# A change to a kernel

A Trainium2 kernel in raw Bass for eight cores. Each change is traced through the code before it is run; then its result is given, and at the end why.

## The inputs

From the reference program:

~~~python
kernel_name = 'mk_sandwich_d1_jaxref_1024_ee7b4f'
~~~

The reference program's inputs, by name, type and shape, before any split over the cores:

~~~text
L0_attn_x: float32 [8, 2048, 1024]
L0_attn_wq: float32 [1024, 1024]
L0_attn_wk: float32 [1024, 1024]
L0_attn_wv: float32 [1024, 1024]
L0_attn_wgq: float32 [1024, 512]
L0_attn_wgk: float32 [1024, 512]
L0_attn_wgv: float32 [1024, 512]
L0_attn_r_out_w: float32 [512, 1024]
L0_attn_gate_local_w: float32 [16, 64]
L0_attn_gate_remote_w: float32 [16, 64]
L0_attn_w_out: float32 [1024, 1024]
L0_ffn_packed_weight: int32 [262144]
L0_ffn_weight_scale: float32 [1]
L0_ffn_bias: float32 [1024]
~~~

## The kernel

This version passes the check below. Parts that the changes do not touch are left out, as marked.

~~~python
import contextlib
import numpy as np
import concourse.bass as bass
import concourse.mybir as mybir
from concourse.bass_utils import run_bass_kernel_spmd
from concourse.alu_op_type import AluOpType as OP
F32 = mybir.dt.float32
BF16 = mybir.dt.bfloat16
I32 = mybir.dt.int32
AF = mybir.ActivationFunctionType
AX = mybir.AxisListType.X
S = 2048
D = 1024
NT = 16
ND = 4
NSLOT = NT * ND
NEG = -1.0e30
MAGIC = 12582912.0
NUNIT = 24
def projection(i):
    return i if i < 8 else i + 4
class Count:
    def __init__(self, sem):
        self.sem = sem
        self.n = 0
    def inc(self, instr):
        self.n += 1
        instr.then_inc(self.sem, 1)
        return self.n
def build_program():
    nc = bass.Bass("TRN2", target_bir_lowering=False, detect_race_conditions=False)
    def hbm_in(name, shape, dt=F32):
        return nc.dram_tensor(name, shape, dt, kind="ExternalInput").ap()
# ... lines 34 to 51 left out
    y_h = nc.dram_tensor("y", [S, D], F32, kind="ExternalOutput").ap()
    def scratch(name, shape):
        return nc.dram_tensor(name, shape, F32, kind="Internal").ap()
# ... lines 55 to 61 left out
    sb = lambda name, shape, dt=F32: es.enter_context(nc.sbuf_tensor(name, shape, dt))
    sem = lambda name: es.enter_context(nc.semaphore(name))
    def generation(*tensors):
        with contextlib.ExitStack() as g:
            return [g.enter_context(nc.sbuf_tensor(*t)) for t in tensors]
    def region(name, size, *generations):
        out = [generation(*g) for g in generations]
        sb(name, [128, size])
        return out
    with es:
# ... lines 72 to 92 left out
        k_ring, v_ring, q_ring = (kr0, kr1, kr2, kr3), (vr0, vr1, vr2, vr3), (qr0, qr1)
        v_diff, Pb, PT, P2 = (vd0, vd1), (Pb0, Pb1), (PTa, PTb), (P2a, P2b)
# ... lines 95 to 132 left out
        xs, mix, remg, z = (xs0, xs1), (mx0, mx1), (rm0, rm1), (z0, z1)
# ... lines 134 to 138 left out
        ppS = es.enter_context(nc.psum_tensor("ppS", [128, 4, 512], F32))
        psum = [ppS[:, i] for i in range(4)]
        psum += [es.enter_context(nc.psum_tensor(f"pp{i}", [128, 512], F32))[:] for i in range(4, 8)]
# ... lines 142 to 173 left out
        p_sc, p_pt, p_pv, p_w = sem("p_sc"), sem("p_pt"), sem("p_pv"), sem("p_w")
# ... lines 175 to 188 left out
        v_nm, v_p2, v_r, v_mix = sem("v_nm"), sem("v_p2"), sem("v_r"), sem("v_mix")
# ... lines 190 to 194 left out
        def width(bk):
            return 64 * (bk + 1)
        def off(bk):
            return 32 if bk < 7 else 0
        def chunks(bk):
            return [min(128, width(bk) - 128 * c) for c in range((bk + 2) // 2)]
        def sync_program(E):
            def load_x(t):
                if t >= 4:
                    E.wait_ge(v_h, t - 3)
                E.dma_start(out=x_ring[t % 4][:], in_=x_h[128 * t:128 * (t + 1), :]
                            ).then_inc(d_x[t % 4], 16)
            def load_w(i, right):
                m, slot = i % 4, i % 2
                if i >= 2:
                    E.wait_ge(p_3 if right else p_2, projection(i - 2) + 1)
                    E.wait_ge(g_t, 4 * (i - 2) + 4)
                    if i < 6:
                        E.wait_ge(v_gr2 if right else v_gl, i - 1)
                E.dma_start(out=w_raw[slot][:, 2 * right:2 * right + 2],
                            in_=(wk_h if i // 4 % 2 else wq_h)[m][:, 2 * right:2 * right + 2
                                                                   ].rearrange(
                                "p c (k n) -> p c k n", n=128)
                            ).then_inc((d_wr if right else d_wl)[slot], 16)
            def load_vB(n, t):
                E.dma_start(out=t[:], in_=wv_h[n]).then_inc(d_vB[n], 16)
# ... lines 221 to 277 left out
            def load_pk(i):
                if i:
                    E.wait_ge(v_pk, 4 * i)
                E.dma_start(out=pk0[:], in_=packed_h[:, 2 * i:2 * i + 2]).then_inc(d_pk, 16)
# ... lines 282 to 288 left out
            def load_wout(k):
                if k == 0:
                    E.wait_ge(p_m, 8)
                E.dma_start(out=(wo_b if k >= 4 else wo_a)[:, k % 4], in_=wout_h[:, k]
                            ).then_inc(d_wo, 16)
            def load_k(T):
                E.dma_start(out=k_ring[T % 4][:], in_=k_d[T]).then_inc(d_k[T % 4], 16)
            def load_v(T):
                E.dma_start(out=v_ring[T % 4][:], in_=v_d[T]).then_inc(d_v[T % 4], 16)
            def load_q(T):
                E.dma_start(out=q_ring[T % 2][:], in_=q_d[T]).then_inc(d_q[T % 2], 16)
            def load_rem(T):
                E.dma_start(out=remg[T % 2][:], in_=rem_d[T]).then_inc(d_rm[T % 2], 16)
            def load_xs(T):
                E.dma_start(out=xs[T % 2][:], in_=x_h[128 * T:128 * (T + 1), :]
                            ).then_inc(d_xs[T % 2], 16)
            def store_rem(bk):
                for mp in range(4):
                    n = 4 * bk + mp
                    E.wait_ge(v_rm, n + 1)
                    E.dma_start(out=rem_d[2 * bk:2 * bk + 2, :, 256 * mp:256 * (mp + 1)
                                          ].rearrange("t p n -> p t n"),
                                in_=rst[n % 2][:]).then_inc(d_rs[n % 2], 16)
            def spread_gates(bk):
                E.wait_ge(a_grT, 2 * bk + 2)
                E.dma_start(out=gr_d[2 * bk:2 * bk + 2].rearrange("t h n -> h t n"),
                            in_=grT[bk % 2][:]).then_inc(d_gr[bk % 2], 16)
                E.wait_ge(d_gr[bk % 2], 16 * (bk // 2 + 1))
                if bk >= 2:
                    E.wait_ge(v_rm, 4 * (bk - 1))
                for hp in range(2):
                    E.dma_start(out=grb[bk % 2][64 * hp:64 * hp + 64],
                                in_=bass.AP(gr_d.tensor, 4096 * bk + 1024 * hp,
                                            [[0, 64], [2048, 2], [1, 1024]])
                                ).then_inc(d_grb[bk % 2], 16)
# ... lines 324 to 344 left out
                    load_q(1)
            E.wait_ge(p_lsc, 16)
            for i in range(2):
                E.wait_ge(d_rs[i], 16 * 4)
            load_rem(0)
            load_rem(1)
            store_rem(6)
            store_rem(7)
            for i in range(2):
                E.wait_ge(d_rs[i], 16 * 16)
            E.wait_ge(p_r, 32)
            load_xs(0)
            load_xs(1)
            def store_y(f):
                E.wait_ge(g_y, f + 1)
                E.dma_start(out=y_h[128 * f:128 * (f + 1), :], in_=yo[f % 2][:]
                            ).then_inc(d_y[f % 2], 16)
            for T in range(2, NT):
                E.wait_ge(p_sc, 4 * ND * (T - 1))
                if T >= 3:
                    load_k(T)
                load_q(T)
                if T >= 3:
                    E.wait_ge(p_pv, ND * (T - 1))
                    if T >= 4:
                        E.wait_ge(g_vd, T - 3)
                    load_v(T)
                E.wait_ge(v_mix, 2 * (T - 1))
                load_rem(T)
                if T >= 3:
                    E.wait_ge(v_y1, T - 2)
                    load_xs(T - 1)
                if T >= 6:
                    store_y(T - 6)
            for f in range(NT - 6, NT):
                if f == NT - 6:
                    E.wait_ge(v_y1, NT - 2)
                    load_xs(NT - 1)
                store_y(f)
            for i in range(2):
                E.wait_ge(d_y[i], 16 * 8)
        def tensor_program(E):
            def transpose_h(t):
                E.wait_ge(v_h, t + 1)
                if t:
                    E.wait_ge(a_hT, 2 * t)
                for half in range(2):
                    for r in range(4):
                        c = 4 * half + r
                        i = E.matmul(psum[6 + half][:, 128 * r:128 * (r + 1)],
                                     h_tm[t % 2][:, 128 * c:128 * (c + 1)], ident[:],
                                     is_transpose=True, start=True, stop=True)
                    i.then_inc(p_hT, 1)
            def factors(u, p):
                P, r = divmod(u, 12)
                block = lambda tb, kh: hfm[:, 2 * P + tb, 4 * kh:4 * kh + 4]
                a = {1: block(0, 0), 2: block(0, 1), 3: h_sum[3], 4: block(1, 1), 5: h_sum[0], 6: h_sum[1],
                     7: h_sum[2]}[p]
                if r >= 8:
                    return a, {1: vB11, 2: vB21, 3: vB22, 4: v_sum[3], 5: v_sum[0], 6: v_sum[1],
                               7: v_sum[2]}[p]
                raw, total = w_raw[r % 2], w_sum[r % 2]
                return a, {1: raw[:, 0], 2: raw[:, 1], 3: raw[:, 3], 4: total[:, 3],
                           5: total[:, 0], 6: total[:, 1], 7: total[:, 2]}[p]
            def wait_weights(u, p):
                P, r = divmod(u, 12)
                if p in (5, 6, 7, 3):
                    E.wait_ge({5: v_s1, 6: g_s2, 7: v_s3, 3: g_s4}[p], 4 * P + 4)
# ... lines 413 to 419 left out
                if p in (1, 2):
                    E.wait_ge(d_wl[i % 2], 16 * (i // 2 + 1))
                elif p == 3:
                    E.wait_ge(d_wr[i % 2], 16 * (i // 2 + 1))
                else:
                    E.wait_ge(g_t, 4 * i + {5: 1, 6: 2, 7: 3, 4: 4}[p])
            def product(u, p, bank, start, done):
# ... lines 427 to 429 left out
                for k in range(4):
                    if r >= 8:
                        j = r - 8
                        i = E.matmul(bank, a[:, k, 128 * j:128 * (j + 1)], b[:, k],
                                     start=start and k == 0, stop=(k == 3),
                                     skip_group_check=True)
                    else:
                        i = E.matmul(bank, b[:, k], a[:, k], start=start and k == 0,
                                     stop=(k == 3), skip_group_check=True)
                i.then_inc(done, 1)
            def piece(u, p, bank, j, done):
                a, b = factors(u, p)
                cols = slice(128 * j, 128 * (j + 1))
                for k in range(4):
                    i = E.matmul(bank[:, cols], b[:, k], a[:, k, cols], start=(j == 0 and k == 0),
                                 stop=(j == 3 and k == 3), skip_group_check=True)
                if j == 3:
                    i.then_inc(done, 1)
            def bank_x(u):
                return psum[(0, 1, 5)[u % 3]]
            def bank_y(u):
                return psum[2 + u % 2]
            def bank_z(u):
                return psum[3 if u == 1 else 4]
            def product_1(u):
                if u >= 3:
                    E.wait_ge(a_c21, u - 2)
                product(u, 1, bank_x(u), True, p_1)
            def product_2(u):
                E.wait_ge(v_c11, u)
                product(u, 2, bank_z(u), True, p_2)
            def product_3(u):
                E.wait_ge(v_c22, u + 1)
                product(u, 3, bank_y(u), False, p_3)
            def product_4(u):
                E.wait_ge(a_u3, u + 1)
                product(u, 4, bank_x(u), False, p_4)
            def product_5(u):
                if u >= 2:
                    E.wait_ge(v_c12, u - 1)
                elif u == 1:
                    E.wait_ge(v_c11, 2)
                product(u, 5, bank_y(u), True, p_5)
            def product_6(u):
                E.wait_ge(a_u1, u + 1)
                product(u, 6, bank_x(u), False, p_6)
            def product_7(u):
                E.wait_ge(a_u2, u + 1)
                product(u, 7, bank_x(u), False, p_7)
# ... lines 479 to 509 left out
            def latents():
                E.wait_ge(d_wg, 32)
                E.wait_ge(v_pool, 16)
                E.wait_ge(a_hT, 32)
                for bank, w in ((6, wgk_s), (7, wgv_s)):
                    for c in range(4):
                        for k in range(8):
                            i = E.matmul(psum[bank][:, 64 * c:64 * c + 64],
                                         w[:, k, 128 * c:128 * (c + 1)], pooled[:, k],
                                         start=(k == 0), stop=(k == 7))
                    i.then_inc(p_gkv, 1)
            def fold():
                E.wait_ge(d_wm, 32)
                E.wait_ge(a_gkv, 4)
                for ib in range(8):
                    if ib >= 2:
                        E.wait_ge(a_m, ib - 1)
                    for c in range(4):
                        i = E.matmul(psum[6 + ib % 2][:, 128 * c:128 * (c + 1)],
                                     wgqT_s[:, c, 128 * ib:128 * (ib + 1)], gkbd[:, c],
                                     start=True, stop=True)
                    i.then_inc(p_m, 1)
            def folded_values(c):
                for half in range(2):
                    n = 2 * c + half
                    if n == 0:
                        E.wait_ge(a_gkv, 4)
                    if n >= 2:
                        E.wait_ge(a_gp, n - 1)
                    E.matmul(psum[6 + n % 2], gvbd[:, c], rout_s[:, c, 512 * half:512 * (half + 1)],
                             start=True, stop=True).then_inc(p_gp, 1)
            for n in range(NUNIT):
                step(n)
# ... lines 543 to 564 left out
            def transpose_latents(t):
                bk = t // 2
                E.wait_ge(v_lp, t + 1)
                if t:
                    E.wait_ge(a_lpT, t)
                for c, rows in enumerate(chunks(bk)):
                    i = E.matmul(psum[5][0:rows, 128 * c:128 * (c + 1)],
                                 lp[t % 2][:, 128 * c:128 * c + rows], ident[:],
                                 is_transpose=True, start=True, stop=True)
                i.then_inc(p_lpT, 1)
                E.wait_ge(v_gr, t + 1)
                if t:
                    E.wait_ge(a_grT, t)
                E.matmul(psum[3][0:16, 0:128], gr_tm[:], ident[:],
                         is_transpose=True, start=True, stop=True).then_inc(p_grT, 1)
            def remote(bk, mp):
                n = 4 * bk + mp
# ... lines 582 to 585 left out
                bank = psum[6 + n % 2]
                rows = chunks(bk)
                for ml in range(2):
                    out = bank[:].rearrange("p (t m n) -> p t m n", t=2, m=2)[:, :, ml]
                    for c, r in enumerate(rows):
                        m = 2 * mp + ml
                        i = E.matmul(out, Gp[0:r, c, 128 * m:128 * (m + 1)], lpT[bk % 2][0:r, c],
                                     start=(c == 0), stop=(c == len(rows) - 1))
                i.then_inc(p_r, 1)
            E.wait_ge(a_m, 8)
# ... lines 596 to 615 left out
            def scores(d):
                t, q = divmod(d, ND)
                if d:
                    E.wait_ge(a_exp, 4 * d)
                else:
                    E.wait_ge(a_gp, 8)
                    E.wait_ge(a_grT, NT)
                if q == 0:
                    E.wait_ge(d_q[t % 2], 16 * (t // 2 + 1))
                    E.wait_ge(d_k[t % 4], 16 * (t // 4 + 1))
                for pair in range(2):
                    for s in range(max(0, 2 - t), 3):
                        for hi in range(2):
                            rows = slice(64 * hi, 64 * hi + 64)
                            p = 2 * q + pair
                            for half in range(2):
                                part = slice(64 * half, 64 * half + 64)
                                a, b = (64 if s == 0 and half else 0), (64 if s == 2 and not half else 128)
                                i = E.matmul(ppS[part, 2 * pair + hi, 128 * s + a:128 * s + b],
                                             q_ring[t % 2][rows, p, part],
                                             k_ring[(t - 2 + s) % 4][rows, p, a:b],
                                             start=True, stop=True,
                                             tile_position=(64 * hi, 64 * half))
                            if s == 2:
                                i.then_inc(p_sc, 1)
            def transpose_p(d, pair):
                t = d // ND
                E.wait_ge(g_sc, 2 * d + pair + 1)
                if d or pair:
                    E.wait_ge(a_pt, 2 * d + pair)
                else:
                    E.wait_ge(v_ls, NT)
                for hi in range(2):
                    for s in range(0 if t else 1, 2):
                        i = E.matmul(psum[4][:, 256 * hi + 128 * s:256 * hi + 128 * (s + 1)],
                                     Pb[d % 2][:, 2 * pair + hi, 128 * s:128 * (s + 1)], ident[:],
                                     is_transpose=True, start=True, stop=True)
                i.then_inc(p_pt, 1)
            def values(d):
                t, q = divmod(d, ND)
                E.wait_ge(a_pt, 2 * d + 2)
                if q == 0:
                    E.wait_ge(d_v[t % 4], 16 * (t // 4 + 1))
                    if t >= 2:
                        E.wait_ge(g_vd, t - 1)
                if d == 0:
                    E.wait_ge(a_lpT, NT)
                elif d % 2 == 0:
                    E.wait_ge(v_mix, d // 2)
                for pair in range(2):
                    p = 2 * q + pair
                    if t >= 2:
                        E.wait_ge(v_p2, 2 * (d - 2 * ND) + pair + 1)
                    for term in range(max(0, 1 - t), 3 if t >= 2 else 2):
                        for hi in range(2):
                            v = (v_ring[(t - 1) % 4], v_ring[(t - 2 if t >= 2 else t) % 4],
                                 v_diff[t % 2])[term]
                            probs = P2[pair][:, hi] if term == 2 else PT[pair][:, hi, term]
                            i = E.matmul(psum[5][64 * hi:64 * hi + 64,
                                                 128 * (p % 4):128 * (p % 4) + 128],
                                         v[:, 128 * p + 64 * hi:128 * p + 64 * hi + 64], probs,
                                         start=(term == max(0, 1 - t)),
                                         stop=(term == (2 if t >= 2 else 1)),
                                         tile_position=(0, 64 * hi))
                i.then_inc(p_pv, 1)
            def out_proj(w, half, *ks):
                for k in ks:
                    if k == 0:
                        E.wait_ge(v_mix, 2 * w + 1)
                        if w or half:
                            E.wait_ge(a_ao, 2 * w + half)
                        else:
                            E.wait_ge(d_wo, 128)
                            E.wait_ge(v_rm, 32)
                    if k == 4:
                        E.wait_ge(v_mix, 2 * w + 2)
                    wo = (wo_b if k >= 4 else wo_a)[:, k % 4, 512 * half:512 * (half + 1)]
                    i = E.matmul(psum[6], mix[w % 2][:, k], wo, start=(k == 0), stop=(k == 7))
                    if k == 7:
                        i.then_inc(p_w, 1)
            def transpose_k(e, half):
                if half:
                    E.wait_ge(a_kT, 2 * e + 1)
                else:
                    E.wait_ge(v_k, e + 1)
                    if e:
                        E.wait_ge(v_z, 2 * e)
                for r in range(4):
                    c = 4 * half + r
                    i = E.matmul(psum[7][:, 128 * r:128 * (r + 1)], u[:, 128 * c:128 * (c + 1)],
                                 ident[:], is_transpose=True, start=True, stop=True)
                i.then_inc(p_kT, 1)
            def ffn(f, half):
                E.wait_ge(a_kT, 2 * f + 2)
                if half:
                    E.wait_ge(v_z, 2 * f + 1)
                if f == 0 and half == 0:
                    E.wait_ge(g_tern, 16)
                for ic in range(8):
                    i = E.matmul(psum[7], kT[:, ic], tern[:, ic, 512 * half:512 * (half + 1)],
                                 start=(ic == 0), stop=(ic == 7))
                i.then_inc(p_f, 1)
            for d in range(ND * (NT + 3)):
                t, q = divmod(d, ND)
                w, e, f = t - 1, t - 2, t - 3
                dense, first, second = 0 <= w < NT, 0 <= e < NT, 0 <= f
                if d < NSLOT:
                    scores(d)
                lo = 4 * (q % 2)
                if dense:
                    out_proj(w, q // 2, lo)
                if 1 <= d <= NSLOT:
                    transpose_p(d - 1, 0)
                if t == 0:
                    remote(6 + q // 2, 2 * (q % 2))
                if dense:
                    out_proj(w, q // 2, lo + 1, lo + 2)
                if 1 <= d <= NSLOT:
                    transpose_p(d - 1, 1)
                if t == 0:
                    remote(6 + q // 2, 2 * (q % 2) + 1)
                if dense:
                    out_proj(w, q // 2, lo + 3)
                if second and q == 0:
                    transpose_k(f, 1)
                if second and q in (1, 2):
                    ffn(f, q - 1)
                if first and q == 3:
                    transpose_k(e, 0)
                if 1 <= d <= NSLOT:
                    values(d - 1)
        def vector_program(E):
            step = Count(v_step)
            def chained(instr):
                E.wait_ge(v_step, step.inc(instr))
            def bn(c, src, half):
                return E.bn_stats(sm[:, c_st + 12 * c + 6 * half:c_st + 12 * c + 6 * half + 6],
                                  src[:, 512 * half:512 * (half + 1)])
            def aggregate(c):
                return E.bn_aggr(col(c_mv + 2 * c, 2), sm[:, c_st + 12 * c:c_st + 12 * c + 12])
# ... lines 756 to 760 left out
            def statistics(t):
                xr = x_ring[t % 4]
                E.wait_ge(d_x[t % 4], 16 * (t // 4 + 1))
                if t:
                    E.wait_ge(v_var1, t)
                bn(0, xr, 0)
                bn(0, xr, 1).then_inc(v_st1, 1)
            def variance(t):
                E.wait_ge(v_st1, t + 1)
                if t:
                    E.wait_ge(a_rs1, t)
                aggregate(0).then_inc(v_var1, 1)
            def normalise(t):
                E.wait_ge(a_rs1, t + 1)
                chained(E.scalar_tensor_tensor(col(c_nb), col(c_mv), -1.0, col(c_rs), OP.mult,
                                               OP.mult))
                if t >= 2:
                    E.wait_ge(p_hT, 2 * (t - 1))
                E.tensor_scalar(h_tm[t % 2][:], x_ring[t % 4][:], col(c_rs), col(c_nb), OP.mult,
                                OP.add).then_inc(v_h, 1)
            def ln1(t):
                statistics(t)
                variance(t)
                normalise(t)
            def pool(t):
                E.wait_ge(a_hT, 2 * t + 2)
                j = t % 4
                E.reduce_sum(pooled[:, :, 4 * t:4 * t + 4],
                             hfm[:, t // 4, :, 128 * j:128 * (j + 1)].rearrange(
                                 "p k (s q) -> p k s q", q=32), axis=AX).then_inc(v_pool, 1)
# ... lines 791 to 823 left out
            def scale(u):
                return 0.125 if u % 12 < 4 else 1.0
            def block_11(u):
                E.wait_ge(p_2, u + 1)
                E.wait_ge(a_u1, u + 1)
                if u:
                    E.wait_ge(d_st[0], 16 * u)
                E.scalar_tensor_tensor(stage[0][:], psum[3 if u == 1 else 4], scale(u), U1[:],
                                       OP.mult, OP.add).then_inc(v_c11, 1)
            def block_22(u):
                E.wait_ge(p_5, u + 1)
                E.wait_ge(a_u3, u + 1)
                if u:
                    E.wait_ge(d_st[2], 16 * u)
                E.scalar_tensor_tensor(stage[2][:], psum[2 + u % 2], scale(u), U3[:],
                                       OP.mult, OP.add).then_inc(v_c22, 1)
            def block_12(u):
                E.wait_ge(p_3, u + 1)
                E.wait_ge(a_u2, u + 1)
                if u:
                    E.wait_ge(d_st[3], 16 * u)
                E.scalar_tensor_tensor(stage[3][:], psum[2 + u % 2], scale(u), U2[:],
                                       OP.mult, OP.add).then_inc(v_c12, 1)
            statistics(0)
            for t in range(8):
# ... lines 849 to 892 left out
            def unpack(n):
                i, pos = divmod(n, 4)
                E.wait_ge(d_pk, 16 * (i + 1))
                if n:
                    E.wait_ge(g_pk, n)
                E.tensor_scalar(pk_t[:], pk0[:], 2 * pos, 3, OP.logical_shift_right, OP.bitwise_and
                                ).then_inc(v_pk, 1)
            E.wait_ge(p_3, NUNIT)
            E.tensor_copy(MW[:, :, 0:32], wg_s[:]).then_inc(v_wgc, 1)
            E.wait_ge(d_small, 80)
            chained(E.tensor_scalar(ws_col, ws_col, 1.0 / 127.0, None, OP.mult))
            def latent_shift(t):
                bk, b = t // 2, t % 2
# ... lines 906 to 910 left out
                seen = psum[4][:, o + w - 64:o + w]
                chained(E.tensor_tensor(seen, seen, lmask[:, b], OP.add))
                every = psum[4][:, o:o + w]
                chained(E.reduce_max(col(c_mx, 8), every.rearrange("p (n h) -> p h n", h=8), axis=AX))
                if t >= 2:
                    E.wait_ge(p_lpT, t - 1)
# ... lines 917 to 920 left out
            def latent_norm(t):
                bk, b = t // 2, t % 2
                w = width(bk)
                E.wait_ge(a_le, 2 * t + 2)
                chained(E.tensor_scalar(gtmp[:], gtmp[:], 1.0, None, OP.add))
                E.reciprocal(gl_s[:, t], gtmp[:, 16:32])
                if t:
                    E.wait_ge(p_grT, t)
                E.reciprocal(gr_tm[:], gtmp[:, 0:16]).then_inc(v_gr, 1)
                probs = lp[b][:, 0:w]
                chained(E.reduce_sum(col(c_sum, 8), probs.rearrange("p (n h) -> p h n", h=8), axis=AX))
                chained(E.reciprocal(col(c_sum, 8), col(c_sum, 8)))
                view = probs.rearrange("p (n h) -> p n h", h=8)
                E.tensor_tensor(view, view, bass.AP(sm, c_sum, [[128, 128], [0, w // 8], [1, 8]]),
                                OP.mult).then_inc(v_lp, 1)
            def gate_remote(bk, mp):
                n = 4 * bk + mp
                E.wait_ge(p_r, n + 1)
                if mp == 0:
                    E.wait_ge(d_grb[bk % 2], 32 * (bk // 2 + 1))
                if n >= 2:
                    E.wait_ge(d_rs[n % 2], 16 * (n // 2))
                E.tensor_tensor(rst[n % 2][:],
                                psum[6 + n % 2].rearrange("p (t n) -> p t n", t=2),
                                grb[bk % 2][:, :, 256 * mp:256 * (mp + 1)], OP.mult
                                ).then_inc(v_rm, 1)
            for t in range(NT):
                latent_shift(t)
                latent_norm(t)
                if t < 4:
                    unpack(t)
                elif t >= 6:
                    unpack(t - 2)
                if t == 5:
                    for mp in range(4):
                        gate_remote(0, mp)
                if t >= 6:
                    gate_remote((t - 4) // 2, 2 * (t % 2))
                    gate_remote((t - 4) // 2, 2 * (t % 2) + 1)
            def shift(d, pair):
                t = d // ND
                heads = ppS[:, 2 * pair:2 * pair + 2]
                every = bass.AP(upper, 0, [[128, 128], [0, 2], [1, 128]])
                oldest = heads[:, :, 0:128] if t >= 2 else bass.AP(sm, 88, [[128, 128], [0, 2],
                                                                            [0, 128]])
                E.wait_ge(p_sc, 4 * d + 2 * pair + 2)
                chained(E.copy_predicated(heads[:, :, 256:384], every, oldest))
                E.reduce_max(col(c_nm + 4 * (d % 2) + 2 * pair, 2),
                             heads[:, :, 128 if t else 256:384], axis=AX, negate=True
                             ).then_inc(v_nm, 1)
            def factor(d):
                t, q = divmod(d, ND)
                c = c_r + 4 * (d % 2)
                E.wait_ge(a_exp, 4 * d + 4)
                if d >= 2:
                    E.wait_ge(g_sc, 2 * d - 2)
                chained(E.reciprocal(col(c, 4), col(c_l + 4 * (d % 2), 4)))
                E.tensor_tensor(col(c, 4), col(c, 4), gl_s[:, t, 4 * q:4 * q + 4], OP.mult
                                ).then_inc(v_r, 1)
            def newest(d, pair):
                E.wait_ge(a_pt, 2 * d + pair + 1)
                E.wait_ge(p_pv, d)
                E.tensor_tensor(P2[pair][:], PT[pair][:, :, 1],
                                bass.AP(lower, 0, [[128, 128], [0, 2], [1, 128]]), OP.mult
                                ).then_inc(v_p2, 1)
            def mix_half(J):
                t, half = divmod(J, 2)
                E.wait_ge(p_pv, 2 * J + 2)
                if half == 0:
                    E.wait_ge(d_rm[t % 2], 16 * (t // 2 + 1))
                if t >= 2:
                    E.wait_ge(p_w, 2 * (t - 1))
                E.tensor_tensor(mix[t % 2][:, 4 * half:4 * half + 4].rearrange("p m n -> p (m n)"),
                                psum[5], remg[t % 2][:, 512 * half:512 * (half + 1)], OP.add
                                ).then_inc(v_mix, 1)
            def residual(e):
                E.wait_ge(a_rs2, e + 1)
                E.scalar_tensor_tensor(col(c_nb2 + e % 3), col(c_mv + 2), -1.0, col(c_rs + 1),
                                       OP.mult, OP.mult)
                if e >= 3:
                    E.wait_ge(g_y, e - 2)
                E.wait_ge(d_xs[e % 2], 16 * (e // 2 + 1))
                E.scalar_tensor_tensor(y1[e % 3][:], ao[e % 2][:], col(c_rs + 1), xs[e % 2][:],
                                       OP.mult, OP.add).then_inc(v_y1, 1)
            def centre(e):
                E.wait_ge(v_var3, e + 1)
                if e:
                    E.wait_ge(p_kT, 2 * e)
                chained(E.tensor_scalar(u[:], y1[e % 3][:], col(c_mv + 4), None, OP.subtract))
            def quantize(e):
                chained(E.reduce_max(col(c_amax), u[:], axis=AX, apply_absolute_value=True))
                E.wait_ge(a_rs3, e + 1)
                chained(E.tensor_scalar(col(c_d), col(c_amax), col(c_rs + 2), 1.0e-5, OP.mult,
                                        OP.max))
                chained(E.reciprocal(col(c_s), col(c_d)))
                chained(E.tensor_scalar(col(c_s), col(c_s), col(c_rs + 2), 127.0, OP.mult, OP.mult))
                E.tensor_scalar(u[:], u[:], col(c_s), MAGIC, OP.mult, OP.add).then_inc(v_k, 1)
                E.tensor_scalar(col(c_fsc + e % 2), col(c_d), ws_col, None, OP.mult)
            def ffn_out(f, half):
                hs = slice(512 * half, 512 * (half + 1))
                E.wait_ge(p_f, 2 * f + half + 1)
                if f >= 2:
                    E.wait_ge(a_n4, f - 1)
                E.scalar_tensor_tensor(z[f % 2][:, hs], psum[7], col(c_fsc + f % 2),
                                       bias_bc[:, hs], OP.mult, OP.add).then_inc(v_z, 1)
            for d in range(ND * (NT + 4)):
                t, q = divmod(d, ND)
                w, e, f, g = t - 1, t - 2, t - 3, t - 4
                dense, first, second, third = 0 <= w < NT, 0 <= e < NT, 0 <= f < NT, 0 <= g < NT
                if d % 2 and 3 <= d <= NSLOT + 1:
                    mix_half((d - 3) // 2)
                if d < NSLOT:
                    shift(d, 0)
                    shift(d, 1)
                if q == 0 and first:
                    E.wait_ge(a_ao, 2 * e + 2)
                    chained(bn(1, ao[e % 2], 1))
                    aggregate(1).then_inc(v_var2, 1)
                if q == 1 and third:
                    E.wait_ge(a_rs4, g + 1)
                    chained(E.scalar_tensor_tensor(col(c_t), col(c_mv + 6), -1.0, col(c_rs + 3),
                                                   OP.mult, OP.mult))
                    E.tensor_tensor(col(c_nb + 3), col(c_t), col(c_nb2 + g % 3), OP.add
                                    ).then_inc(v_nb4, 1)
                if q == 1 and first:
                    E.wait_ge(v_y1, e + 1)
                    bn(2, y1[e % 3], 0)
                if q == 2 and second:
                    ffn_out(f, 0)
                if q == 3 and second:
                    ffn_out(f, 1)
                if 2 * ND < d <= NSLOT:
                    newest(d - 1, 0)
                if d < NSLOT:
                    factor(d)
                if 2 * ND < d <= NSLOT:
                    newest(d - 1, 1)
                if q == 0 and first:
                    residual(e)
                if q == 1 and first:
                    chained(bn(2, y1[e % 3], 1))
                    aggregate(2).then_inc(v_var3, 1)
                    centre(e)
                if q == 2 and first:
                    quantize(e)
                if q == 3 and second:
                    E.wait_ge(v_z, 2 * f + 2)
                    bn(3, z[f % 2], 0)
                    chained(bn(3, z[f % 2], 1))
                    aggregate(3).then_inc(v_var4, 1)
                if q == 3 and dense:
# ... lines 1072 to 1078 left out
        def scalar_program(E):
            lns = Count(a_ln)
            def rsqrt(c, done):
                E.wait_ge(a_ln, lns.inc(E.activation(col(c_rs + c), col(c_mv + 2 * c + 1), AF.Ln,
                                                     bias=eps)))
                E.activation(col(c_rs + c), col(c_rs + c), AF.Exp, scale=-0.5).then_inc(done, 1)
            def rs1(t):
                E.wait_ge(v_var1, t + 1)
                if t:
                    E.wait_ge(v_h, t)
                rsqrt(0, a_rs1)
            def hT_out(t):
                for half in range(2):
                    E.wait_ge(p_hT, 2 * t + half + 1)
                    E.copy(hfm[:, t // 4, 4 * half:4 * half + 4, 128 * (t % 4):128 * (t % 4) + 128],
                           psum[6 + half][:].rearrange("p (k n) -> p k n", n=128)
                           ).then_inc(a_hT, 1)
            def scale(u):
                return 0.125 if u % 12 < 4 else 1.0
            def partial(u, out, done, taken, freed):
                E.wait_ge(done, u + 1)
                if u:
                    E.wait_ge(freed, u)
                E.activation(out[:], psum[(0, 1, 5)[u % 3]], AF.Copy, scale=scale(u)
                             ).then_inc(taken, 1)
            def block_21(u):
                E.wait_ge(p_4, u + 1)
                if u:
                    E.wait_ge(d_st[1], 16 * u)
                E.activation(stage[1][:], psum[(0, 1, 5)[u % 3]], AF.Copy, scale=scale(u)
                             ).then_inc(a_c21, 1)
            def store(u, n, done):
                P, r = divmod(u, 12)
                rows, half = int(n in (1, 2)), int(n in (2, 3))
                E.wait_ge(done, u + 1)
                if r >= 8:
                    out = v_d[8 * P + 4 * rows + r - 8, :, 512 * half:512 * (half + 1)]
                    src = stage[n][:]
                else:
                    tb = 2 * P + rows
                    out = (k_d if r >= 4 else q_d)[4 * tb:4 * tb + 4, :, 4 * half + r % 4
                                                   ].rearrange("t p n -> p t n")
                    src = stage[n][:].rearrange("p (t n) -> p t n", n=128)
                E.dma_start(out=out, in_=src).then_inc(d_st[n], 16)
            def latents_out():
                E.wait_ge(v_zero, 1)
                for j, dst in ((0, gkbd), (1, gvbd)):
                    E.wait_ge(p_gkv, j + 1)
                    for hp in range(2):
                        rows = slice(64 * hp, 64 * hp + 64)
                        E.activation(dst[rows, :, 64 * hp:64 * hp + 64],
                                     psum[6 + j][rows, 0:256].rearrange("p (c n) -> p c n", n=64),
                                     AF.Copy, scale=1.0 / 32.0).then_inc(a_gkv, 1)
# ... lines 1132 to 1168 left out
            def fold_out():
                for ib in range(8):
                    E.wait_ge(p_m, ib + 1)
                    E.copy(MW[:, ib, 32:544].rearrange("p (n h) -> p h n", h=8),
                           psum[6 + ib % 2][:].rearrange("p (h n) -> p h n", n=64)
                           ).then_inc(a_m, 1)
            def folded_values_out(c):
                for half in range(2):
                    n = 2 * c + half
                    E.wait_ge(p_gp, n + 1)
                    E.wait_ge(d_st[n % 4], 16 * (NUNIT + n // 4))
                    E.copy(stage[n % 4][:], psum[6 + n % 2]).then_inc(a_gp, 1)
                    E.wait_ge(a_gp, n + 1)
                    E.dma_start(out=g_d[2 * c:2 * c + 2, :, 512 * half:512 * (half + 1)
                                        ].rearrange("h n o -> (h n) o"), in_=stage[n % 4][:]
                                ).then_inc(d_st[n % 4], 16)
# ... lines 1185 to 1189 left out
            def latent_exp(t):
                w = width(t // 2)
                E.wait_ge(v_ls, t + 1)
                E.activation(gtmp[:], gtmp[:], AF.Exp, scale=-1.0).then_inc(a_le, 1)
                E.activation(lp[t % 2][:, 0:w], lp[t % 2][:, 0:w], AF.Exp, scale=0.125
                             ).then_inc(a_le, 1)
# ... lines 1196 to 1221 left out
            latents_T_out(NT - 1)
            def exps(d, pair):
                n = 256 if d >= ND else 128
                for hi in range(2):
                    j = 2 * pair + hi
                    E.wait_ge(v_nm, 2 * d + pair + 1)
                    if d >= 2:
                        E.wait_ge(p_pt, 2 * d - 2)
                    E.activation(Pb[d % 2][:, j, 256 - n:256], ppS[:, j, 384 - n:384],
                                 AF.Exp, bias=col(c_nm + 4 * (d % 2) + j),
                                 accum_out=col(c_l + 4 * (d % 2) + j)).then_inc(a_exp, 1)
            def p_out(d, pair):
                E.wait_ge(p_pt, 2 * d + pair + 1)
                if d:
                    E.wait_ge(p_pv, d)
                src = psum[4].rearrange("p (h s n) -> p h s n", s=2, n=128)
                if d >= ND:
                    E.copy(PT[pair][:], src).then_inc(a_pt, 1)
                else:
                    E.copy(PT[pair][:, :, 1], src[:, :, 1]).then_inc(a_pt, 1)
            def attn_out(w, half):
                E.wait_ge(p_w, 2 * w + half + 1)
                if w >= 2:
                    E.wait_ge(v_y1, w - 1)
                E.copy(ao[w % 2][:, 512 * half:512 * (half + 1)], psum[6]).then_inc(a_ao, 1)
            def kT_out(e, half):
                E.wait_ge(p_kT, 2 * e + half + 1)
                if e:
                    E.wait_ge(p_f, 2 * e)
                E.activation(kT[:, 4 * half:4 * half + 4],
                             psum[7].rearrange("p (c n) -> p c n", n=128), AF.Identity,
                             bias=unmagic).then_inc(a_kT, 1)
# ... lines 1254 to 1290 left out
        def gpsimd_program(E):
# ... lines 1292 to 1333 left out
            def unpack(n):
                i, pos = divmod(n, 4)
                out = tern[:, 2 * i:2 * i + 2, 256 * pos:256 * (pos + 1)]
                E.wait_ge(v_pk, n + 1)
                if n == 0:
                    E.wait_ge(p_3, NUNIT)
                E.tensor_copy(out, pk_t[:]).then_inc(g_pk, 1)
                E.wait_ge(g_pk, n + 1)
                E.tensor_scalar(out, out, 1.0, None, OP.subtract).then_inc(g_tern, 1)
# ... lines 1343 to 1356 left out
            for d in range(ND * (NT + 4)):
# ... lines 1358 to 1369 left out
                if q == 3 and 2 <= T < NT:
                    E.wait_ge(d_v[T % 4], 16 * (T // 4 + 1))
                    if T >= 4:
                        E.wait_ge(p_pv, ND * (T - 1))
                    E.tensor_tensor(v_diff[T % 2][:], v_ring[T % 4][:], v_ring[(T - 2) % 4][:],
                                    OP.subtract).then_inc(g_vd, 1)
# ... lines 1376 to 1381 left out
            def _(E):
                tensor_program(E)
            @block.vector
            def _(E):
                vector_program(E)
            @block.scalar
            def _(E):
                scalar_program(E)
            @block.gpsimd
            def _(E):
                gpsimd_program(E)
            @block.sync
            def _(E):
                sync_program(E)
    return nc
def _host_constants():
    ident = np.eye(128, dtype=np.float32)
    r = np.arange(128)[:, None]
    upper = (np.arange(128)[None, :] > r).astype(np.int32)
    lower = (r <= np.arange(128)[None, :]).astype(np.float32)
    n = np.repeat(np.arange(8), 8)[None, :]
    even = np.where(n <= r // 32, 0.0, NEG)
    odd = np.where(n <= 4 + r // 32, 0.0, NEG)
    return ident, upper, lower, np.concatenate([even, odd], axis=1).astype(np.float32)
# ... lines 1406 to 1411 left out
    def by_blocks(w):
        return np.ascontiguousarray(f32(w).reshape(2, 4, 128, 2, 4, 128).transpose(4, 2, 3, 0, 1, 5)
                                    ).reshape(4, 128, 4, 512)
    def by_row(w):
        k = w.shape[0] // 128
        return np.ascontiguousarray(f32(w).reshape(k, 128, w.shape[1]).transpose(1, 0, 2))
# ... lines 1418 to 1441 left out
~~~

## The check

Each version is built for the chip and then run in the instruction-level simulator with its race detector on. The run must end, and the outputs must be finite and agree with the reference within bounds. A version can fail by a data race, a semaphore race, a deadlock, NaN or inf, wrong values, a read of memory that it has not written, or a refusal by the build. The simulator fills memory that was never written with NaN and refuses most reads of bytes that still belong to an earlier tile.

## Change 1, to the kernel above

~~~diff
--- before.py
+++ after.py
@@ -369,7 +369,7 @@
                     if T >= 4:
                         E.wait_ge(g_vd, T - 3)
                     load_v(T)
-                E.wait_ge(v_mix, 2 * (T - 1))
+                E.wait_ge(v_mix, ND * (T - 1))
                 load_rem(T)
                 if T >= 3:
                     E.wait_ge(v_y1, T - 2)
@@ -641,6 +641,8 @@
             def transpose_p(d, pair):
                 t = d // ND
                 E.wait_ge(g_sc, 2 * d + pair + 1)
+                if pair == 0 and d:
+                    E.wait_ge(v_mix, d)
                 if d or pair:
                     E.wait_ge(a_pt, 2 * d + pair)
                 else:
@@ -660,35 +662,47 @@
                         E.wait_ge(g_vd, t - 1)
                 if d == 0:
                     E.wait_ge(a_lpT, NT)
-                elif d % 2 == 0:
-                    E.wait_ge(v_mix, d // 2)
+                else:
+                    E.wait_ge(v_mix, d)
+                middle, newer, older = (v_ring[(t - 1) % 4], v_ring[t % 4], v_ring[(t - 2) % 4])
+                both, lo, hi_q = (0, 128), (0, 64), (64, 128)
+                first = [] if t == 0 else [(middle, 0, both)]
+                if t < 2:
+                    terms = [first + [(newer, 1, both)]] * 2
+                else:
+                    terms = [first + [(older, 1, lo), (newer, 1, hi_q), (v_diff[t % 2], 2, lo)],
+                             first + [(older, 1, both), (v_diff[t % 2], 2, hi_q)]]
                 for pair in range(2):
                     p = 2 * q + pair
-                    if t >= 2:
-                        E.wait_ge(v_p2, 2 * (d - 2 * ND) + pair + 1)
-                    for term in range(max(0, 1 - t), 3 if t >= 2 else 2):
-                        for hi in range(2):
-                            v = (v_ring[(t - 1) % 4], v_ring[(t - 2 if t >= 2 else t) % 4],
-                                 v_diff[t % 2])[term]
-                            probs = P2[pair][:, hi] if term == 2 else PT[pair][:, hi, term]
-                            i = E.matmul(psum[5][64 * hi:64 * hi + 64,
-                                                 128 * (p % 4):128 * (p % 4) + 128],
-                                         v[:, 128 * p + 64 * hi:128 * p + 64 * hi + 64], probs,
-                                         start=(term == max(0, 1 - t)),
-                                         stop=(term == (2 if t >= 2 else 1)),
-                                         tile_position=(0, 64 * hi))
+                    for n in range(4):
+                        if n == 2 and t >= 2:
+                            E.wait_ge(v_p2, 2 * (d - 2 * ND) + pair + 1)
+                        for part in range(2):
+                            if n >= len(terms[part]):
+                                continue
+                            v, which, (a, b) = terms[part][n]
+                            rows = slice(64 * part, 64 * part + 64)
+                            base = 128 * pair
+                            for hi in range(2):
+                                probs = P2[pair][rows, hi, a:b] if which == 2 else PT[pair][rows, hi,
+                                                                                           which, a:b]
+                                i = E.matmul(psum[5 - part][64 * hi:64 * hi + 64, base + a:base + b],
+                                             v[rows, 128 * p + 64 * hi:128 * p + 64 * hi + 64], probs,
+                                             start=(n == 0), stop=(n == len(terms[part]) - 1),
+                                             skip_group_check=True,
+                                             tile_position=(64 * part, 64 * hi))
                 i.then_inc(p_pv, 1)
             def out_proj(w, half, *ks):
                 for k in ks:
                     if k == 0:
-                        E.wait_ge(v_mix, 2 * w + 1)
+                        E.wait_ge(v_mix, 4 * w + 2)
                         if w or half:
                             E.wait_ge(a_ao, 2 * w + half)
                         else:
                             E.wait_ge(d_wo, 128)
                             E.wait_ge(v_rm, 32)
                     if k == 4:
-                        E.wait_ge(v_mix, 2 * w + 2)
+                        E.wait_ge(v_mix, 4 * w + 4)
                     wo = (wo_b if k >= 4 else wo_a)[:, k % 4, 512 * half:512 * (half + 1)]
                     i = E.matmul(psum[6], mix[w % 2][:, k], wo, start=(k == 0), stop=(k == 7))
                     if k == 7:
@@ -983,16 +997,17 @@
                 E.tensor_tensor(P2[pair][:], PT[pair][:, :, 1],
                                 bass.AP(lower, 0, [[128, 128], [0, 2], [1, 128]]), OP.mult
                                 ).then_inc(v_p2, 1)
-            def mix_half(J):
-                t, half = divmod(J, 2)
-                E.wait_ge(p_pv, 2 * J + 2)
-                if half == 0:
+            def mix_slot(d):
+                t, q = divmod(d, ND)
+                E.wait_ge(p_pv, d + 1)
+                if q == 0:
                     E.wait_ge(d_rm[t % 2], 16 * (t // 2 + 1))
                 if t >= 2:
                     E.wait_ge(p_w, 2 * (t - 1))
-                E.tensor_tensor(mix[t % 2][:, 4 * half:4 * half + 4].rearrange("p m n -> p (m n)"),
-                                psum[5], remg[t % 2][:, 512 * half:512 * (half + 1)], OP.add
-                                ).then_inc(v_mix, 1)
+                out = mix[t % 2][:, 2 * q:2 * q + 2].rearrange("p m n -> p (m n)")
+                chained(E.tensor_tensor(out, psum[5][:, 0:256], remg[t % 2][:, 256 * q:256 * (q + 1)],
+                                        OP.add))
+                E.tensor_tensor(out, psum[4][:, 0:256], out, OP.add).then_inc(v_mix, 1)
             def residual(e):
                 E.wait_ge(a_rs2, e + 1)
                 E.scalar_tensor_tensor(col(c_nb2 + e % 3), col(c_mv + 2), -1.0, col(c_rs + 1),
@@ -1027,8 +1042,8 @@
                 t, q = divmod(d, ND)
                 w, e, f, g = t - 1, t - 2, t - 3, t - 4
                 dense, first, second, third = 0 <= w < NT, 0 <= e < NT, 0 <= f < NT, 0 <= g < NT
-                if d % 2 and 3 <= d <= NSLOT + 1:
-                    mix_half((d - 3) // 2)
+                if 2 <= d <= NSLOT + 1:
+                    mix_slot(d - 2)
                 if d < NSLOT:
                     shift(d, 0)
                     shift(d, 1)
~~~

### Trace

1. The diff, hunk by hunk.
- `load_rem(T)`: the wait becomes `v_mix >= 4*(T-1)`.
- `transpose_p`: gains `v_mix >= d` for pair 0 when d > 0; it touches psum[4].
- `values`: waits `v_mix >= d` every slot. It splits the 128 key rows into two parts with `tile_position=(64 * part, 64 * hi)`; part 0 goes to psum[5] and part 1 to psum[4], columns `128*pair`. It reads `v_ring[t % 4]` for t >= 2 as well.
- `out_proj`: waits become 4w+2 and 4w+4.
- `mix_half` becomes `mix_slot`: two adds per slot, one `v_mix` increment, and remg and mix in 256-column steps.
- Vector loop: `mix_slot(d - 2)` for 2 <= d <= 65.

2. Count of `v_mix`. The loop gives slots 0 to 63, one increment each, 64 in all. `out_proj` of w reads `mix[w % 2][:, k]`. Slot 4w+q writes blocks 2q and 2q+1, so k 0..3 needs slots 4w and 4w+1, a count of 4w+2; k 4..7 needs 4w+4. For w = 15 that is 62 and 64, both reached. `load_rem(T)` overwrites the buffer of tile T-2, whose last slot is 4(T-1)-1, so its increment brings the count to 4(T-1). For T = 2 that is 4, for T = 15 it is 56. All printed waits are rescaled consistently.

3. Does the key split compute the same sum? Previously, for t >= 2, the result was middle·PT0 + older·PT1 + (newer-older)·P2, with `lower = (r <= column)`, so P2 is PT1 where key <= query.
- Part 0, keys 0..63: queries 64..127 always have key <= query, so the last two terms reduce to newer·PT1, matching `(newer, 1, hi_q)`. Queries 0..63 keep older·PT1 plus diff·P2, both listed with `lo`.
- Part 1, keys 64..127: queries 0..63 always have key > query, so only older remains. Queries 64..127 keep older plus diff. The list is `(older, 1, both), (v_diff[t % 2], 2, hi_q)`.
- t = 1: middle then newer. t = 0: newer alone, PT index 1, the only half `p_out` writes there.
The sum over both parts equals the old sum.

4. Accumulation bits. At n = 0 each matmul has `start=True` over all 128 columns of its pair. For t = 2, part 0: n=0 overwrites 128 columns, n=1 adds columns 0..63, n=2 adds 64..127, n=3 adds 0..63. Part 1 ends at n=2. Could pair 1's start spoil pair 0? As the Trainium skill's PSUM page states, the start clears bits over bank × written quadrants, not data. Pair 0 has issued its last matmul by then, so nothing more accumulates there. hi 0 and hi 1 occupy different quadrants. The final `stop` covers only part of the columns; `skip_group_check=True` is set, and stop has no effect on the bits.

5. Do two row tiles meet in one bank? `psum[5 - part]` gives row tile 0 only psum[5] and row tile 64 only psum[4]. The collision that the PSUM page describes between different row tiles is therefore avoided. Operands start at partition 64·part on both sides and output at 64·hi, matching `tile_position`; K and M are 64, legal slices of V, PT and P2.

6. psum[4] now has two users. For slot d, `transpose_p(d, 0)` and `(d, 1)` write it and Scalar `p_out` reads it. `values(d)` first waits `a_pt >= 2d+2`, so both Scalar reads are complete. The Vector reads in `mix_slot(d)` wait `p_pv >= d+1`. The next writer, `transpose_p(d+1, 0)`, waits `v_mix >= d+1`, posted by the second add. First trip: `transpose_p(0, 0)` skips this and waits `v_ls`; values(0) waits a_pt 2; transpose_p(1,0) waits v_mix 1. Last: transpose_p(63,0) waits v_mix 63. Can Scalar and Vector read the bank together? `p_out(d+1)` needs `p_pt` of transposes that already waited for the mix. Closed.

7. psum[5]: `values(d)` waits `v_mix >= d`, so slot d-1 has been read out before columns 0..255 are reused. At d = 0 the `a_lpT` wait remains. The former columns 256..511 have no reader in `mix_slot`.

8. `p_pv` sits on the last matmul; for t >= 2 that is part 0, n=3, while part 1's last matmul came earlier on another row tile. Does the increment cover it? The TensorE page states that concurrent tiled matmuls end in program order, so a single increment on the last one is sound.

9. Inputs of `values`. The `d_v` wait at q = 0 covers `v_ring[t % 4]`, newly read for t >= 2. Its reload, `load_v(t+4)`, waits `p_pv >= 4(t+3)`; the older slot's reload, load_v(t+2), waits `p_pv >= 4(t+1)`, which is after tile t. v_diff keeps `g_vd >= t-1`. P2 is read first at n=2 in part 1, directly after the `v_p2` wait at n=2, and again at n=3. PT and P2 overwriters wait `p_pv >= d`.

10. `mix_slot`. The first add reads psum[5] and remg into out; `chained` waits for its completion, so the second add, psum[4] plus out, sees landed data. Each instruction has one PSUM input, as the PSUM page demands. remg is loaded per tile, and d_rm is waited at q = 0; Vector order carries it to q 1..3. Overwriting mix waits `p_w >= 2(t-1)`, which is tile t-2 projected. The layout 128·p equals 256q + 128·pair.

11. Can the new waits cycle? At tensor trip d, `transpose_p(d-1,0)` needs `mix_slot(d-2)`, the first call of Vector trip d, which needs `values(d-2)` from tensor trip d-1. Vector trip d-1 needs `scores(d-1)` and transposes of slot d-2, both in tensor trip d-1. `values(d-2)` needs `newest(d-2)`, Vector trip d-1. At d = 4w+5, `out_proj` k = 4 needs mix_slot(4w+3), again Vector trip d, first. Does mixing on even trips hold up `shift(d)`? It needs `scores(d)`, which follows `values(d-2)` in the tensor queue already. At d = 64 and 65, with no shift, slots 62 and 63 are mixed, and out_proj(15) receives 64.

12. Sync: `load_rem(t)` waits for slots through tile t-2, last mixed at Vector trip 4t-3. Its first consumer is trip 4t+2, later than that. No circle appears among the printed waits. The omitted Scalar loop order and the omitted gpsimd lines are not shown; no verdict rests on them.

13. The printed lines close the arithmetic, the counts, bank ownership and the dependency order. The riskiest access is part 1 writing psum[4] between transposes; `E.wait_ge(a_pt, 2 * d + 2)` closes its front and `E.wait_ge(v_mix, d)` in `transpose_p` its back. The forecast is that the version passes.

Verdict before the run: it passes the check (chance of passing: 90 in 100).

### Result

The version passed the check. It also gave the right result on a Trainium2 chip.

## Why change 1 passed

A near version failed with a data race:

~~~text
PsumBankConflict: PSUM bank conflict (core 0): PE WRITE(pp5) and the earlier PE WRITE(pp5) both use PSUM bank 5, partitions 0-31, and nothing orders them: the earlier instruction is PE instruction #1301 and engine PE is only synchronized with PE instructions through #1292. PSUM collision: two Tensor Engine matmuls from different row tiles (stationary operands at SBUF partitions 0 and 64, tiling mode 64x64) write the same PSUM bank quadrant (partitions 0-63 and 0-63) without ordering. The PE array runs different row tiles of one tiling mode concurrently; on trn2 this is NRT error 1004 (PSUM_COLLISION) at 4 or more fp32 columns per matmul and silently wrong sums at 1-2 columns.
[cut]
~~~

From that version to this one:

~~~diff
--- before.py
+++ after.py
@@ -642,4 +642,6 @@
                 t = d // ND
                 E.wait_ge(g_sc, 2 * d + pair + 1)
+                if pair == 0 and d:
+                    E.wait_ge(v_mix, d)
                 if d or pair:
                     E.wait_ge(a_pt, 2 * d + pair)
@@ -681,9 +683,9 @@
                             v, which, (a, b) = terms[part][n]
                             rows = slice(64 * part, 64 * part + 64)
-                            base = 256 * part + 128 * pair
+                            base = 128 * pair
                             for hi in range(2):
                                 probs = P2[pair][rows, hi, a:b] if which == 2 else PT[pair][rows, hi,
                                                                                            which, a:b]
-                                i = E.matmul(psum[5][64 * hi:64 * hi + 64, base + a:base + b],
+                                i = E.matmul(psum[5 - part][64 * hi:64 * hi + 64, base + a:base + b],
                                              v[rows, 128 * p + 64 * hi:128 * p + 64 * hi + 64], probs,
                                              start=(n == 0), stop=(n == len(terms[part]) - 1),
@@ -1006,5 +1008,5 @@
                 chained(E.tensor_tensor(out, psum[5][:, 0:256], remg[t % 2][:, 256 * q:256 * (q + 1)],
                                         OP.add))
-                E.tensor_tensor(out, psum[5][:, 256:512], out, OP.add).then_inc(v_mix, 1)
+                E.tensor_tensor(out, psum[4][:, 0:256], out, OP.add).then_inc(v_mix, 1)
             def residual(e):
                 E.wait_ge(a_rs2, e + 1)
~~~

The easiest place to break is `values`, which now splits the 128 keys between two row tiles through `tile_position=(64 * part, 64 * hi)`. For a given `hi`, both parts write the same output partitions, and no wait orders their matmuls against each other (the `v_p2` wait at n = 2 waits only for Vector's `P2`).

The line that keeps this right is `psum[5 - part][64 * hi:64 * hi + 64, base + a:base + b]`: row tile 0 writes bank 5 and row tile 64 writes bank 4. The near version sent both to `psum[5]`, separated only by `base = 256 * part + 128 * pair`. Its message reports two PE writes of `pp5` from stationary operands at partitions 0 and 64. The pair is likely a part 0 and a part 1 matmul with `hi` = 0. The rule is in the message and on the skill's PSUM page: different row tiles of one tiling mode may not write one bank quadrant unordered, and disjoint columns do not help.

Bank 4 also receives the transposes. `E.wait_ge(a_pt, 2 * d + 2)` holds `values` until Scalar has copied them out. The added `E.wait_ge(v_mix, d)` in `transpose_p` holds the next transposes until the add reading `psum[4][:, 0:256]` is done. Omitting that wait while keeping the bank split was not run.

The trace in hindsight. The forecast was right. Step 5 decided it: separate banks per row tile, the difference from the near version that removes the reported fault. Step 6 closed the sharing of bank 4 that this creates.

Two wordings are false. Step 1's "every slot": `values` waits `v_mix` for d = 1 to 63 only, since d = 0 takes `a_lpT`; step 7 says so. Step 9's "directly after the `v_p2` wait": part 0's two `newer` matmuls at n = 2 come first; the wait still precedes the P2 read. The other counts hold on recounting.

Step 12 names the omitted Scalar loop order and gpsimd lines and rests nothing on them. The passing runs settle that doubt about a cycle for this program, as well as step 8's single `p_pv` increment.

To carry over. When a change splits a matmul's contraction over row tiles, check that unordered matmuls of different row tiles write different PSUM banks wherever their output quadrants coincide. Then check each bank so gained for its earlier users, and find the waits that order them on both sides.
